# A change to a kernel

A Trainium2 kernel in Tile. Each change is traced through the code before it is run; then its result is given, and at the end why.

## The inputs

From the reference program:

~~~python
kernel_name = 'mk_adj_seq_d1_adj_256_870abe'
def setup_inputs(seed: int = 0):
    np.random.seed(seed)
    _w = jnp.asarray
    def _rec_inputs():
        import jax
        import jax.numpy as jnp
        _gk = jax.random.key(seed)
        x = -9.806e-05 + 1 * jax.random.normal(jax.random.fold_in(_gk, 1), (16, 1024, 256), jnp.float32)
        _a = jax.random.bernoulli(jax.random.fold_in(_gk, 2), 0.00390625, (1024, 1024))
        _a = jnp.logical_or(_a, jnp.swapaxes(_a, -1, -2))
        _a = jnp.logical_or(_a, jnp.eye(1024, dtype=bool))
        _af = _a.astype(jnp.float32)
        _af = _af * jax.random.uniform(jax.random.fold_in(_gk, 3), (1024, 1024), jnp.float32, 0.05, 0.189921)
        adj = _af
        return x, adj
    x, adj = _rec_inputs()
    def _L0_gnn_setup():
        import jax, jax.numpy as jnp
        import numpy as np
        B, C, D = (16, 128, 256)
        key = jax.random.key(seed)
        ks = jax.random.split(key, 12)
        s = 0.05
        return {'h_t': jax.random.normal(ks[0], (B, C, D), jnp.float32), 'A_a': jax.random.normal(ks[1], (C, C), jnp.float32) * s, 'A_m': jax.random.normal(ks[2], (C, C), jnp.float32) * s, 'W1': jax.random.normal(ks[3], (2 * D, D), jnp.float32) * s, 'b1': jax.random.normal(ks[4], (D,), jnp.float32) * s, 'W2': jax.random.normal(ks[5], (D, 1), jnp.float32) * s, 'b2': jax.random.normal(ks[6], (1,), jnp.float32) * s, 'Wa': jax.random.normal(ks[7], (D, D), jnp.float32) * s, 'ba': jax.random.normal(ks[8], (D,), jnp.float32) * s, 'Wm': jax.random.normal(ks[9], (D, D), jnp.float32) * s, 'bm': jax.random.normal(ks[10], (D,), jnp.float32) * s, 'beta1': jnp.float32(1.0), 'beta2': jnp.float32(1.0), 'beta3': jnp.float32(1.0)}
    _L0_gnn_all = _L0_gnn_setup()
    _L0_gnn_in = {k: v for k, v in _L0_gnn_all.items() if k in ('W1', 'b1', 'W2', 'b2', 'Wa', 'ba', 'Wm', 'bm', 'beta1', 'beta2', 'beta3', )}
    del _L0_gnn_all
    return {
        "x": x,
        "adj": adj,
        "L0_gnn_W1": _L0_gnn_in["W1"],
        "L0_gnn_b1": _L0_gnn_in["b1"],
        "L0_gnn_W2": _L0_gnn_in["W2"],
        "L0_gnn_b2": _L0_gnn_in["b2"],
        "L0_gnn_Wa": _L0_gnn_in["Wa"],
        "L0_gnn_ba": _L0_gnn_in["ba"],
        "L0_gnn_Wm": _L0_gnn_in["Wm"],
        "L0_gnn_bm": _L0_gnn_in["bm"],
        "L0_gnn_beta1": _L0_gnn_in["beta1"],
        "L0_gnn_beta2": _L0_gnn_in["beta2"],
        "L0_gnn_beta3": _L0_gnn_in["beta3"],
    }
~~~

## The kernel

This version passes the check below.

~~~python
from contextlib import ExitStack
import concourse.bass as bass
import concourse.tile as tile
from concourse import bass_isa, mybir
from concourse._compat import with_exitstack
from concourse.masks import make_identity
FP = mybir.dt.float32
FR = mybir.dt.float32r
I32 = mybir.dt.int32
AF = mybir.ActivationFunctionType
ALU = mybir.AluOpType
AX = mybir.AxisListType
P = 128
@with_exitstack
def kernel_body(
    ctx: ExitStack,
    tc: tile.TileContext,
    x: bass.AP,
    xT: bass.AP,
    adj: bass.AP,
    adjT: bass.AP,
    W1: bass.AP,
    b1: bass.AP,
    W2: bass.AP,
    b2: bass.AP,
    Wa: bass.AP,
    ba: bass.AP,
    Wm: bass.AP,
    bm: bass.AP,
    beta1: bass.AP,
    beta2: bass.AP,
    beta3: bass.AP,
    out: bass.AP,
):
    nc = tc.nc
    B, N, D = x.shape
    NT = N // P
    DC = D // P
    GB = 4
    NG = B // GB
    GD = GB * D
    W = 64
    NW = P // W
    TW = 5
    E = TW * P
    S = 24
    RC = 5 + S
    BIG = float(N * N)
    assert D == 256 and DC == 2 and NW == 2 and S % 8 == 0
    const = ctx.enter_context(tc.tile_pool(name="const", bufs=1))
    dram = ctx.enter_context(tc.tile_pool(name="dram", bufs=1, space=bass.MemoryType.DRAM))
    table = [dram.tile([N, 2 * GD], FP, name=f"table{g}") for g in range(NG)]
    who = [dram.tile([P, E], FP, name=f"who{w}") for w in range(NT * NW)]
    adj_flat = adjT.rearrange("v (u one) -> (v u) one", one=1)
    x_rows = x.rearrange("b n d -> n b d")
    xT_rows = xT.rearrange("b (c p) n -> p (b c) n", p=P)
    def load_rows(src, n, name):
        t = const.tile([P, n], FP, name=name)
        nc.scalar.dma_start(t, bass.AP(tensor=src.tensor, offset=src.offset, ap=[[0, P], [1, n]]))
        return t
    def load_weights(src, name):
        t = const.tile([P, DC, D], FP, name=name)
        nc.scalar.dma_start(t, src.rearrange("(c p) k -> p c k", p=P))
        return t
    w_u = load_weights(W1[0:D], "w_u")
    w_v = load_weights(W1[D:2 * D], "w_v")
    b1_b = load_rows(b1, D, "b1_b")
    w2_b = load_rows(W2, D, "w2_b")
    b2_b = load_rows(b2, 1, "b2_b")
    def iota(shape, pattern, base, step, name):
        t = const.tile(shape, FP, name=name)
        nc.gpsimd.iota(t, pattern=pattern, base=base, channel_multiplier=step,
                       allow_small_or_imprecise_dtypes=True)
        return t
    ident = const.tile([P, P], FP, name="ident")
    make_identity(nc, ident)
    ukey = iota([P, N], [[-1, N]], N, 0, "ukey")
    slot = iota([P, E], [[1, E]], 0, 0, "slot")
    slot_of = iota([P, TW], [[P, TW]], 0, 1, "slot_of")
    nth = iota([P, S], [[1, S]], 0, 0, "nth")
    place = iota([P, W], [[1, W]], 0, 0, "place")
    row = iota([P, 1], [[0, 1]], 0, 1, "row")
    row_of = iota([P, NW, 2, W], [[W, NW], [0, 2], [1, W]], 0, 0, "row_of")
    in_block = iota([P, P], [[1, P]], 0, 0, "in_block")
    mine = const.tile([P, NW, P], FP, name="mine")
    nc.vector.tensor_scalar(mine, row_of.rearrange("p w t v -> p w (t v)"), row, None, ALU.is_equal)
    before = const.tile([P, NW, P], FP, name="before")
    nc.vector.tensor_scalar(before, row_of.rearrange("p w t v -> p w (t v)"), row, None, ALU.is_gt)
    swap = const.tile([P, P], FR, name="swap")
    far = iota([P, NW, W], [[-W, NW], [1, W]], W, 0, "far")
    nc.vector.tensor_scalar(swap, far.rearrange("p w v -> p (w v)"), row, None, ALU.is_equal)
    late = const.tile([P, 1], FP, name="late")
    nc.vector.tensor_scalar(late, row, float(W), None, ALU.is_ge)
    nc.vector.tensor_scalar(before[:, 1, :], before[:, 1, :], late, None, ALU.mult)
    ahead = const.tile([P, NW, W], FP, name="ahead")
    for w in range(NW):
        nc.vector.tensor_copy(ahead[:, w, :], before[:, w, :W])
    uidx = const.tile([P, NT * NW, TW], I32, name="uidx")
    vidx = const.tile([P, NT * NW, TW], I32, name="vidx")
    val = const.tile([P, NT * NW, TW], FP, name="val")
    onehot = const.tile([P, NT * NW, TW, W], mybir.dt.bfloat16, name="onehot")
    thr = const.tile([P, NT], FP, name="thr")
    rest = const.tile([P, NT], FP, name="rest")
    nc.gpsimd.memset(val, 0.0)
    turns = const.tile([P, NT + 1], I32, name="turns")
    main = ctx.enter_context(ExitStack())
    gat = main.enter_context(tc.tile_pool(name="gat", bufs=1))
    one = main.enter_context(tc.tile_pool(name="one", bufs=1))
    big = main.enter_context(tc.tile_pool(name="big", bufs=2))
    pvp = main.enter_context(tc.tile_pool(name="pvp", bufs=NT))
    wk = main.enter_context(tc.tile_pool(name="wk", bufs=3))
    psc = main.enter_context(tc.tile_pool(name="psc", bufs=2, space=bass.MemoryType.PSUM))
    psa = main.enter_context(tc.tile_pool(name="psa", bufs=1, space=bass.MemoryType.PSUM))
    psm = main.enter_context(tc.tile_pool(name="psm", bufs=2, space=bass.MemoryType.PSUM))
    def small(name):
        return psm.tile([P, 512], FP, name="misc")
    def aside(vt):
        return psc.tile([P, GD], FP, name="pc") if vt < EARLY else small("pl")
    def lists(vt):
        adj_b = big.tile([P, N], FP, name="adj_b", bufs=2)
        nc.sync.dma_start(adj_b, adjT[vt * P:(vt + 1) * P, :])
        yield
        R = wk.tile([P, RC], FP, name="R", bufs=2)
        top = R[:, 5:5 + S]
        count = wk.tile([P, 1], FP, name="count", bufs=2)
        key = big.tile([P, N], FP, name="key", bufs=2)
        nc.vector.scalar_tensor_tensor(key, adj_b, 0.0, ukey, ALU.not_equal, ALU.mult)
        nc.scalar.activation(adj_b, key, AF.Sign, accum_out=count)
        for s in range(0, S, 8):
            yield
            nc.vector.max(top[:, s:s + 8], key)
            if s + 8 < S:
                nc.vector.scalar_tensor_tensor(key, key, top[:, s + 7:s + 8], key, ALU.is_lt, ALU.mult)
        used = wk.tile([P, S], FP, name="used", bufs=2)
        nc.vector.tensor_scalar(used, top, 0.0, None, ALU.is_gt, ALU.add, accum_out=R[:, 0:1])
        nc.vector.memset(R[:, 1:2], 0.0)
        nc.vector.tensor_scalar(R[:, 2:3], row, float(N), float(vt * P * N), ALU.mult, ALU.add)
        nc.vector.memset(R[:, 3:4], 1.0)
        nc.vector.scalar_tensor_tensor(R[:, 4:5], late, -float(W), row, ALU.mult, ALU.add)
        yield
        pw = aside(vt)
        for w in range(NW):
            nc.tensor.matmul(pw[:, w * RC:(w + 1) * RC], mine[:, w, :], R, start=True, stop=True)
        for w in range(NW):
            nc.tensor.matmul(pw[:, NW * RC + w:NW * RC + w + 1], before[:, w, :], R[:, 0:1], start=True, stop=True)
        nc.tensor.matmul(pw[:, NW * RC + NW:NW * RC + NW + 1], ahead.rearrange("p w v -> p (w v)"), R[:, 0:1],
                         start=True, stop=True)
        yield
        Rw = wk.tile([P, NW * RC + NW + 1], FP, name="Rw", bufs=2)
        nc.vector.tensor_copy(Rw, pw[:, :NW * RC + NW + 1])
        held = wk.tile([P, 1], FP, name="held", bufs=2)
        nc.vector.tensor_scalar(held, Rw[:, NW * RC + NW:], -1.0, float(E), ALU.mult, ALU.add)
        nc.vector.tensor_scalar(held, held, 0.0, R[:, 0:1], ALU.max, ALU.min)
        nc.vector.tensor_tensor(rest[:, vt:vt + 1], count, held, ALU.subtract)
        none = wk.tile([P, 1], FP, name="none", bufs=2)
        nc.vector.tensor_scalar(none, held, 0.0, float(N + 1), ALU.is_equal, ALU.mult)
        nc.vector.tensor_scalar(held, held, -1.0, None, ALU.add)
        last = wk.tile([P, 1], FP, name="last", bufs=2)
        nc.vector.scalar_tensor_tensor(used, nth, held, top, ALU.is_equal, ALU.mult, accum_out=last)
        nc.vector.tensor_tensor(thr[:, vt:vt + 1], last, none, ALU.add)
        for w in range(NW):
            i = vt * NW + w
            Rv = Rw[:, w * RC:(w + 1) * RC]
            first = Rw[:, NW * RC + w:NW * RC + w + 1]
            nc.vector.tensor_tensor(Rv[:, 0:1], Rv[:, 0:1], first, ALU.add)
            nc.vector.tensor_copy(Rv[:, 1:2], first)
            early = wk.tile([P, E], FP, name="early", bufs=1)
            nc.vector.tensor_scalar(early, slot, Rv[:, 0:1], None, ALU.is_lt)
            mark = big.tile([P, E], FR, name="made", bufs=1)
            nc.vector.scalar_tensor_tensor(mark, slot, first, early, ALU.is_ge, ALU.mult)
            nc.sync.dma_start(who[i], mark.bitcast(FP))
            yield
            pe = aside(vt)
            for j in range(TW):
                nc.tensor.matmul(pe[:, j * RC:(j + 1) * RC], mark[0:W, j * P:(j + 1) * P].bitcast(FP), Rv[0:W, :],
                                 start=True, stop=True)
            yield
            L = wk.tile([P, TW, RC], FP, name="L", bufs=2)
            nc.vector.tensor_copy(L, pe[:, :TW * RC].rearrange("p (j r) -> p j r", r=RC))
            s_of = wk.tile([P, TW], FP, name="s_of", bufs=2)
            nc.vector.tensor_tensor(s_of, slot_of, L[:, :, 1], ALU.subtract)
            eq = wk.tile([P, TW, S], FP, name="eq", bufs=2)
            nc.vector.tensor_tensor(eq, nth.unsqueeze(1).to_broadcast([P, TW, S]),
                                    s_of.unsqueeze(2).to_broadcast([P, TW, S]), ALU.is_equal)
            nc.vector.tensor_tensor(eq, eq, L[:, :, 5:], ALU.mult)
            k_of = wk.tile([P, TW], FP, name="k_of", bufs=2)
            nc.vector.tensor_reduce(k_of, eq, AX.X, ALU.add)
            nc.vector.tensor_scalar(uidx[:, i, :], k_of, -1.0, float(N), ALU.mult, ALU.add)
            nc.vector.tensor_tensor(k_of, L[:, :, 2], k_of, ALU.subtract)
            nc.vector.scalar_tensor_tensor(k_of, L[:, :, 3], -BIG, k_of, ALU.mult, ALU.add)
            nc.vector.tensor_scalar(vidx[:, i, :], k_of, BIG + N, None, ALU.add)
            nc.vector.tensor_tensor(onehot[:, i], place.unsqueeze(1).to_broadcast([P, TW, W]),
                                    L[:, :, 4:5].to_broadcast([P, TW, W]), ALU.is_equal)
            yield
            for j in range(TW):
                nc.gpsimd.indirect_dma_start(
                    out=val[:, i, j:j + 1], out_offset=None, in_=adj_flat,
                    in_offset=bass.IndirectOffsetOnAxis(ap=vidx[:, i, j:j + 1], axis=0),
                    bounds_check=N * N - 1, oob_is_err=False)
    def count_rest():
        longest = const.tile([P, NT], FP, name="longest")
        nc.gpsimd.partition_all_reduce(longest, rest, P, bass_isa.ReduceOp.max)
        most = const.tile([P, 1], FP, name="most")
        nc.vector.tensor_reduce(most, longest, AX.X, ALU.max)
        nc.vector.tensor_copy(turns[:, :NT], longest)
        nc.vector.tensor_copy(turns[:, NT:], most)
    due = {}
    def after(step, f):
        due.setdefault(step, []).append(f)
    pv = {}
    def rows(g, nt, now):
        hT = big.tile([P, GB, DC, P], FP, name="hT")
        nc.sync.dma_start(hT.rearrange("p b c n -> p (b c) n"),
                          xT_rows[:, g * GB * DC:(g + 1) * GB * DC, nt * P:(nt + 1) * P])
        step = yield
        nc.sync.dma_start(table[g][nt * P:(nt + 1) * P, GD:].rearrange("n (b d) -> n b d", b=GB),
                          x_rows[nt * P:(nt + 1) * P, g * GB:(g + 1) * GB, :])
        tab = one.tile([P, GD], FP, name="tab")
        for h in range(2):
            k = slice(2 * h * D, (2 * h + 2) * D)
            for wt in (w_u, w_v):
                p = small("p")
                for bb in range(2):
                    for c in range(DC):
                        nc.tensor.matmul(p[:, bb * D:(bb + 1) * D], hT[:, 2 * h + bb, c, :], wt[:, c, :],
                                         start=(c == 0), stop=(c == DC - 1))
                if wt is w_u:
                    nc.scalar.copy(tab[:, k], p)
                    if h == 1:
                        nc.sync.dma_start(table[g][nt * P:(nt + 1) * P, :GD], tab)
                else:
                    def keep(h=h, k=k, p=p):
                        if h == 0:
                            pv[g, nt] = pvp.tile([P, GD], FP, name="pv")
                        nc.vector.tensor_tensor(pv[g, nt][:, k].rearrange("p (b d) -> p b d", b=2),
                                                p.rearrange("p (b d) -> p b d", b=2),
                                                b1_b.unsqueeze(1).to_broadcast([P, 2, D]), ALU.add)
                    if now:
                        keep()
                    else:
                        after(step + 1, keep)
                if h == 0 or wt is w_u:
                    step = yield
    cuts = {}
    def halves(g, vt):
        top = one.tile([P, GD], FR, name="top")
        nc.scalar.copy(top, pv[g, vt])
        yield
        X = cuts[g, vt] = big.tile([P, NW, GD], FR, name="X")
        low = one.tile([P, GD], FR, name="low")
        nc.vector.tensor_tensor(low, pv[g, vt], top.bitcast(FP), ALU.subtract)
        for w in range(NW):
            s = slice(w * W, (w + 1) * W)
            nc.scalar.copy(X[s, w, :], pv[g, vt][s])
            yield
        for h in range(2):
            k = slice(2 * h * D, (2 * h + 2) * D)
            pl = small("pl")
            nc.tensor.matmul(pl, swap, low[:, k], start=True, stop=True)
            for w in range(NW):
                s = slice((1 - w) * W, (2 - w) * W)
                nc.scalar.copy(X[s, w, k], pl[s])
            yield
        del pv[g, vt]
    NF = 5
    fetched = []
    for i in range(NF):
        t = gat.tile([P, 2 * GD], FP, name=f"fetched{i}")
        nc.gpsimd.memset(t, 0.0)
        fetched.append(t)
    def chain(*gens):
        for gen in gens:
            yield from gen
    EARLY = 4
    engines = mybir.EngineType
    main.enter_context(tc.manual_schedule(
        engines={engines.PE, engines.DVE, engines.Activation, engines.Pool, engines.SP}))
    first = chain(*[rows(0, nt, True) for nt in range(NT)])
    pair = [lists(0), lists(1)]
    next(pair[0])
    next(first)
    next(pair[1])
    nxt = 2
    parts = None
    for m in range(4 * NT):
        try:
            first.send(None)
        except StopIteration:
            pass
        if m == 4:
            parts = halves(0, 0)
        if parts:
            next(parts, None)
        for i in range(2):
            if m < 2 and i == 1:
                continue
            if pair[i] and next(pair[i], 0) == 0:
                pair[i] = lists(nxt) if nxt < EARLY else None
                nxt += 1
                if pair[i]:
                    next(pair[i])
    for i in range(2):
        for _ in pair[i] or ():
            pass
    w_a = load_weights(Wa, "w_a")
    w_m = load_weights(Wm, "w_m")
    bias = load_rows(bm, D, "bias")
    ba_b = load_rows(ba, D, "ba_b")
    be1 = load_rows(beta1, 1, "be1")
    be2 = load_rows(beta2, 1, "be2")
    be3 = load_rows(beta3, 1, "be3")
    nc.vector.tensor_scalar(ba_b, ba_b, be2, None, ALU.mult)
    nc.vector.scalar_tensor_tensor(bias, bias, be3, ba_b, ALU.mult, ALU.add)
    nc.vector.tensor_scalar(w_a, w_a, be2, None, ALU.mult)
    nc.vector.tensor_scalar(w_m, w_m, be3, None, ALU.mult)
    T = TW * NW
    BS = NG * NT
    def where(n):
        k, s = divmod(n, T)
        g, vt = divmod(k, NT)
        w, j = divmod(s, TW)
        return k, g, vt, w, j
    marks, pcs, accs, hbs, LTs, lefts = {}, {}, {}, {}, {}, {}
    def fetch(n):
        k, g, vt, w, j = where(n)
        nc.gpsimd.indirect_dma_start(
            out=fetched[n % NF], out_offset=None, in_=table[g],
            in_offset=bass.IndirectOffsetOnAxis(ap=uidx[:, vt * NW + w, j:j + 1], axis=0),
            bounds_check=N - 1, oob_is_err=False)
    def load_mark(q):
        marks[q] = big.tile([P, E], FR, name="mark")
        nc.sync.dma_start(marks[q].bitcast(FP), who[q % (NT * NW)])
    def expand(n):
        k, g, vt, w, j = where(n)
        pcs[n] = psc.tile([P, GD], FP, name="pc")
        for h in range(2):
            c = slice(2 * h * D, (2 * h + 2) * D)
            nc.tensor.matmul(pcs[n][:, c], marks[n // TW][:, j * P:(j + 1) * P], cuts[g, vt][:, w, c],
                             start=True, stop=True)
    def left_adj(n):
        k, g, vt, w, j = where(n)
        i = vt * NW + w
        lefts[n] = wk.tile([P, GB, 2, W], FP, name="left")
        nc.scalar.activation(lefts[n][:, :, w, :], onehot[:, i, j, :].unsqueeze(1).to_broadcast([P, GB, W]),
                             AF.Copy, scale=val[:, i, j:j + 1])
    def gate(n):
        k, g, vt, w, j = where(n)
        t = big.tile([P, GB, D], FP, name="t")
        nc.vector.tensor_tensor(t, fetched[n % NF][:, :GD].rearrange("p (b d) -> p b d", b=GB),
                                pcs.pop(n).rearrange("p (b d) -> p b d", b=GB), ALU.add)
        sc = wk.tile([P, GB], FP, name="sc")
        for b in range(GB):
            nc.vector.scalar_tensor_tensor(t[:, b, :], t[:, b, :], 0.0, w2_b,
                                           ALU.max, ALU.mult, accum_out=sc[:, b:b + 1])
        gt = wk.tile([P, GB], FP, name="gt")
        nc.scalar.activation(gt, sc, AF.Sigmoid, bias=b2_b)
        for b in range(GB):
            nc.scalar.activation(lefts[n][:, b, 1 - w, :], lefts[n][:, b, w, :], AF.Copy, scale=gt[:, b:b + 1])
    def aggregate(n):
        k, g, vt, w, j = where(n)
        if j == 0:
            accs[n // TW] = psa.tile([P, GB, D], FP, name="acc")
        left, f = lefts.pop(n), fetched[n % NF]
        for b in range(GB):
            nc.tensor.matmul(accs[n // TW][:, b, :], left[:, b].rearrange("p k v -> p (k v)"),
                             f[:, GD + b * D:GD + (b + 1) * D],
                             start=(j == 0 and b % 2 == 0), stop=(j == TW - 1), skip_group_check=True)
    def window_end(q, step):
        k, w = divmod(q, NW)
        ev = one.tile([P, GB, D], FP, name="ev")
        nc.scalar.copy(ev, accs.pop(q))
        m0, a0 = w * W, (1 - w) * W
        def times_h():
            nc.vector.tensor_tensor(ev[m0:m0 + W], ev[m0:m0 + W], hbs[k][m0:m0 + W], ALU.mult)
        after(step + 1, times_h)
        def turn_over():
            if w == 0:
                LTs[k] = one.tile([P, GB * DC, 2, P], FP, name="LT")
            LT = LTs[k]
            for q in range(2):
                pt = small("pt")
                for i in range(4):
                    b, c = divmod(q * 4 + i, DC)
                    nc.tensor.transpose(pt[:, i * P:(i + 1) * P], ev[:, b, c * P:(c + 1) * P], ident)
                src = pt.rearrange("p (i s) -> p i s", i=4)
                nc.scalar.copy(LT[:, q * 4:q * 4 + 4, 0, w * W:(w + 1) * W], src[:, :, m0:m0 + W])
                nc.scalar.copy(LT[:, q * 4:q * 4 + 4, 1, w * W:(w + 1) * W], src[:, :, a0:a0 + W])
        return turn_over
    def block_end(k, step):
        g, vt = divmod(k, NT)
        hb = hbs[k]
        after(step + 1, lambda: nc.vector.scalar_tensor_tensor(
            hb, hb, be1, bias.unsqueeze(1).to_broadcast([P, GB, D]), ALU.mult, ALU.add))
        for h in range(2):
            pz = small("pz")
            for bb in range(2):
                b = 2 * h + bb
                for i, wt in enumerate((w_m, w_a)):
                    for c in range(DC):
                        nc.tensor.matmul(pz[:, bb * D:(bb + 1) * D], LTs[k][:, b * DC + c, i, :], wt[:, c, :],
                                         start=(i == 0 and c == 0), stop=(i == 1 and c == DC - 1))
                if bb == 0:
                    step = yield
            def add(h=h, pz=pz):
                nc.vector.tensor_tensor(hb[:, 2 * h:2 * h + 2, :], pz.rearrange("p (b d) -> p b d", b=2),
                                        hb[:, 2 * h:2 * h + 2, :], ALU.add)
                if h == 1:
                    nc.sync.dma_start(out[g * GB:(g + 1) * GB, vt * P:(vt + 1) * P, :].rearrange("b p d -> p b d"), hb)
            after(step + 1, add)
            step = yield
        del hbs[k], LTs[k]
    more = chain(*[lists(vt) for vt in range(EARLY, NT)])
    turn = end = parts = None
    ahead_rows = chain(*[rows(1, nt, False) for nt in range(NT)])
    next(ahead_rows)
    load_mark(0)
    for n in range(2):
        expand(n)
    left_adj(0)
    for n in range(NF):
        fetch(n)
    total = BS * T
    for n in range(total + T):
        k, s = divmod(n, T)
        g, vt = divmod(k, NT)
        if s == 0:
            if k < BS:
                hbs[k] = big.tile([P, GB, D], FP, name="h_blk")
                nc.sync.dma_start(hbs[k], x_rows[vt * P:(vt + 1) * P, g * GB:(g + 1) * GB, :])
            parts = halves(*divmod(k + 1, NT)) if k + 1 < BS else None
        if s == 5 and vt == NT - 1 and g + 2 < NG:
            ahead_rows = chain(*[rows(g + 2, nt, False) for nt in range(NT)])
            next(ahead_rows)
        if n % TW == 0 and n + TW < total:
            load_mark(n // TW + 1)
        if 1 <= n <= total:
            aggregate(n - 1)
            if n - 1 + NF < total:
                fetch(n - 1 + NF)
        if n < total:
            gate(n)
            if n + 1 < total:
                left_adj(n + 1)
        for f in due.pop(n, ()):
            f()
        if n % TW == 0 and 1 <= n <= total:
            turn = window_end(n // TW - 1, n)
        if n < total:
            next(more, None)
        if s in (2, 8) and turn:
            turn()
            turn = None
        if s == 3 and k > 0:
            end = block_end(k - 1, n)
            next(end)
        elif s in (4, 5, 6) and k > 0:
            end.send(n)
            if s == 6:
                next(end, None)
        if parts and s >= 1:
            next(parts, None)
        if ahead_rows and not (s >= 5 and vt == NT - 1) and (s in (0, 1, 7, 9) or s == 8 and vt % 2):
            try:
                ahead_rows.send(n)
            except StopIteration:
                ahead_rows = None
        if n + 2 < total:
            expand(n + 2)
        if n == 60:
            count_rest()
    assert not due and next(more, None) is None
    main.close()
    any_left = nc.values_load(turns[0:1, NT:NT + 1], min_val=0, max_val=N,
                              skip_runtime_bounds_check_because="a count of at most N")
    with tc.If(any_left > 0):
        with ExitStack() as s2:
            fb = s2.enter_context(tc.tile_pool(name="fb", bufs=1))
            fw = s2.enter_context(tc.tile_pool(name="fw", bufs=2))
            fps = s2.enter_context(tc.tile_pool(name="fps", bufs=1, space=bass.MemoryType.PSUM))
            for vt in range(NT):
                hb = fb.tile([P, B, D], FP, name="fb_h")
                nc.sync.dma_start(hb, x_rows[vt * P:(vt + 1) * P, :, :])
                pvb = fb.tile([P, B, D], FP, name="fb_pv")
                for b in range(B):
                    hT = fw.tile([P, DC, P], FP, name="fb_hT")
                    nc.sync.dma_start(hT, xT_rows[:, b * DC:(b + 1) * DC, vt * P:(vt + 1) * P])
                    pp = fps.tile([P, D], FP, name="fb_pp")
                    for c in range(DC):
                        nc.tensor.matmul(pp, hT[:, c, :], w_v[:, c, :], start=(c == 0), stop=(c == DC - 1))
                    nc.vector.tensor_tensor(pvb[:, b, :], pp, b1_b, ALU.add)
                adj_b = fb.tile([P, N], FP, name="fb_adj")
                nc.sync.dma_start(adj_b, adjT[vt * P:(vt + 1) * P, :])
                key = fb.tile([P, N], FP, name="fb_key")
                nc.vector.scalar_tensor_tensor(key, adj_b, 0.0, ukey, ALU.not_equal, ALU.mult)
                nc.vector.scalar_tensor_tensor(key, key, thr[:, vt:vt + 1], key, ALU.is_lt, ALU.mult)
                am = fb.tile([P, 2, B, D], FP, name="fb_am")
                nc.vector.memset(am, 0.0)
                f = fb.tile([P, 2 * GD], FP, name="fb_f")
                nc.vector.memset(f, 0.0)
                n_turns = nc.values_load(turns[0:1, vt:vt + 1], min_val=0, max_val=N,
                                         skip_runtime_bounds_check_because="a count of at most N")
                with tc.For_i(0, n_turns, 1):
                    top = fw.tile([P, 8], FP, name="fb_top")
                    nc.vector.max(top, key)
                    idx = fw.tile([P, 1], I32, name="fb_idx")
                    nc.vector.tensor_scalar(idx, top[:, 0:1], -1.0, float(N), ALU.mult, ALU.add)
                    v1 = fw.tile([P, 1], FP, name="fb_val")
                    pick = fw.tile([P, N], FP, name="fb_pick", bufs=1)
                    nc.vector.scalar_tensor_tensor(pick, ukey, top[:, 0:1], adj_b, ALU.is_equal, ALU.mult,
                                                   accum_out=v1)
                    nc.vector.scalar_tensor_tensor(key, key, top[:, 0:1], key, ALU.is_lt, ALU.mult)
                    for g in range(NG):
                        nc.gpsimd.indirect_dma_start(
                            out=f, out_offset=None, in_=table[g],
                            in_offset=bass.IndirectOffsetOnAxis(ap=idx, axis=0),
                            bounds_check=N - 1, oob_is_err=False)
                        sc = fw.tile([P, GB], FP, name="fb_sc")
                        for b in range(GB):
                            hid = fw.tile([P, D], FP, name="fb_hid")
                            nc.vector.tensor_tensor(hid, f[:, b * D:(b + 1) * D], pvb[:, g * GB + b, :], ALU.add)
                            nc.vector.scalar_tensor_tensor(hid, hid, 0.0, w2_b, ALU.max, ALU.mult,
                                                           accum_out=sc[:, b:b + 1])
                        wt = fw.tile([P, GB], FP, name="fb_wt")
                        nc.scalar.activation(wt, sc, AF.Sigmoid, bias=b2_b)
                        nc.vector.tensor_scalar(wt, wt, v1, None, ALU.mult)
                        for b in range(GB):
                            hu = f[:, GD + b * D:GD + (b + 1) * D]
                            gb = g * GB + b
                            nc.vector.scalar_tensor_tensor(am[:, 0, gb, :], hu, v1, am[:, 0, gb, :],
                                                           ALU.mult, ALU.add)
                            nc.vector.scalar_tensor_tensor(am[:, 1, gb, :], hu, wt[:, b:b + 1], am[:, 1, gb, :],
                                                           ALU.mult, ALU.add)
                nc.vector.tensor_tensor(am[:, 0], am[:, 0], hb, ALU.mult)
                ob = out[:, vt * P:(vt + 1) * P, :].rearrange("b p d -> p b d")
                nc.sync.dma_start(hb, ob)
                for b in range(B):
                    pt = fps.tile([P, 2, DC, P], FP, name="fb_pt")
                    lt = fw.tile([P, 2, DC, P], FP, name="fb_lt")
                    for k in range(2):
                        for c in range(DC):
                            nc.tensor.transpose(pt[:, k, c, :], am[:, k, b, c * P:(c + 1) * P], ident)
                    nc.vector.tensor_copy(lt, pt)
                    pz = fps.tile([P, D], FP, name="fb_pz")
                    for k, w in enumerate((w_m, w_a)):
                        for c in range(DC):
                            nc.tensor.matmul(pz, lt[:, k, c, :], w[:, c, :],
                                             start=(k == 0 and c == 0), stop=(k == 1 and c == DC - 1))
                    nc.vector.tensor_tensor(hb[:, b, :], pz, hb[:, b, :], ALU.add)
                nc.sync.dma_start(ob, hb)
_W = ["W1", "b1", "W2", "b2", "Wa", "ba", "Wm", "bm", "beta1", "beta2", "beta3"]
_OUTS = [((16, 1024, 256), "float32")]
def kernel(**inputs):
    import numpy as _np
    import concourse.bacc as _bacc
    import concourse.tile as _tile
    from concourse import mybir as _mybir
    from concourse.bass_utils import run_bass_kernel_spmd as _run
    nc = _bacc.Bacc("TRN2", target_bir_lowering=False, num_devices=1)
    x, adj = _np.asarray(inputs["x"]), _np.asarray(inputs["adj"])
    laid = {"x": x, "xT": x.transpose(0, 2, 1), "adj": adj, "adjT": adj.T}
    for name in _W:
        a = _np.asarray(inputs["L0_gnn_" + name])
        laid[name] = a if name in ("W1", "Wa", "Wm") else a.reshape(-1)
    arrays, args = {}, []
    for name, a in laid.items():
        a = _np.ascontiguousarray(a)
        arrays[f"in_{name}_dram"] = a
        args.append(nc.dram_tensor(f"in_{name}_dram", a.shape, _mybir.dt.from_np(a.dtype), kind="ExternalInput").ap())
    for i, (shape, dtype) in enumerate(_OUTS):
        dt = _mybir.dt.from_np(_np.dtype(dtype))
        args.append(nc.dram_tensor(f"out_{i}_dram", shape, dt, kind="ExternalOutput").ap())
    with _tile.TileContext(nc) as tc:
        kernel_body(tc, *args)
    r = _run(nc, [arrays], core_ids=[0])
    return r.results[0]["out_0_dram"]
~~~

## The check

Each version is built for the chip and then run in the instruction-level simulator with its race detector on. The run must end, and the outputs must be finite and agree with the reference within bounds. A version can fail by a data race, a semaphore race, a deadlock, NaN or inf, wrong values, a read of memory that it has not written, or a refusal by the build. The simulator fills memory that was never written with NaN and refuses most reads of bytes that still belong to an earlier tile. Tile gives a tile its slot at its first write; tiles of one tag take their slots in the order in which the code first writes them, while other ready work may be reordered; a deadlock over slots is found when the kernel is built. The race detector takes semaphore waits and drains, with what follows from them, as order. Queue order serves between TensorE's matmuls and transposes, except in the row-tile case below; on another engine it does not order a compute instruction's write after an earlier compute instruction's read, whatever the distance. It also counts as data races, when nothing orders them, two engines on one PSUM bank and 32-partition quadrant, reads included; two matmuls from different row tiles of one tiling mode into one bank and quadrant; and two Pool instructions in which different Q7 cores both read or both write the same 16 partitions, the cores being counted from each operand's start partition. A wait on an engine's compute instruction covers its earlier compute instructions. Most reads of SBUF or PSUM bytes last written under another tensor's name are refused, padding included.

## Change 1, to the kernel above

~~~diff
--- before.py
+++ after.py
@@ -74,14 +74,18 @@
         return t
     ident = const.tile([P, P], FP, name="ident")
     make_identity(nc, ident)
-    ukey = iota([P, N], [[-1, N]], N, 0, "ukey")
+    ones = const.tile([P, 2], FP, name="ones")
+    nc.vector.memset(ones[:, 0:1], 1.0)
+    nc.vector.memset(ones[:, 1:2], -1.0)
+    ukey = const.tile([P, N], FP, name="ukey")
+    nc.vector.tensor_tensor_scan(ukey, ones[:, 0:1].to_broadcast([P, N]), ones[:, 1:2].to_broadcast([P, N]),
+                                 float(N + 1), ALU.mult, ALU.add)
     slot = iota([P, E], [[1, E]], 0, 0, "slot")
     slot_of = iota([P, TW], [[P, TW]], 0, 1, "slot_of")
     nth = iota([P, S], [[1, S]], 0, 0, "nth")
     place = iota([P, W], [[1, W]], 0, 0, "place")
     row = iota([P, 1], [[0, 1]], 0, 1, "row")
     row_of = iota([P, NW, 2, W], [[W, NW], [0, 2], [1, W]], 0, 0, "row_of")
-    in_block = iota([P, P], [[1, P]], 0, 0, "in_block")
     mine = const.tile([P, NW, P], FP, name="mine")
     nc.vector.tensor_scalar(mine, row_of.rearrange("p w t v -> p w (t v)"), row, None, ALU.is_equal)
     before = const.tile([P, NW, P], FP, name="before")
@@ -117,15 +121,15 @@
     def aside(vt):
         return psc.tile([P, GD], FP, name="pc") if vt < EARLY else small("pl")
     def lists(vt):
-        adj_b = big.tile([P, N], FP, name="adj_b", bufs=2)
-        nc.sync.dma_start(adj_b, adjT[vt * P:(vt + 1) * P, :])
+        key = big.tile([P, N], FP, name="key", bufs=2)
+        nc.sync.dma_start(key, adjT[vt * P:(vt + 1) * P, :])
         yield
         R = wk.tile([P, RC], FP, name="R", bufs=2)
         top = R[:, 5:5 + S]
         count = wk.tile([P, 1], FP, name="count", bufs=2)
-        key = big.tile([P, N], FP, name="key", bufs=2)
-        nc.vector.scalar_tensor_tensor(key, adj_b, 0.0, ukey, ALU.not_equal, ALU.mult)
-        nc.scalar.activation(adj_b, key, AF.Sign, accum_out=count)
+        unread = one.tile([P, N], mybir.dt.bfloat16, name="unread")
+        nc.vector.scalar_tensor_tensor(key, key, 0.0, ukey, ALU.not_equal, ALU.mult)
+        nc.scalar.activation(unread, key, AF.Sign, accum_out=count)
         for s in range(0, S, 8):
             yield
             nc.vector.max(top[:, s:s + 8], key)
@@ -147,7 +151,7 @@
                          start=True, stop=True)
         yield
         Rw = wk.tile([P, NW * RC + NW + 1], FP, name="Rw", bufs=2)
-        nc.vector.tensor_copy(Rw, pw[:, :NW * RC + NW + 1])
+        nc.scalar.copy(Rw, pw[:, :NW * RC + NW + 1])
         held = wk.tile([P, 1], FP, name="held", bufs=2)
         nc.vector.tensor_scalar(held, Rw[:, NW * RC + NW:], -1.0, float(E), ALU.mult, ALU.add)
         nc.vector.tensor_scalar(held, held, 0.0, R[:, 0:1], ALU.max, ALU.min)
@@ -168,15 +172,15 @@
             nc.vector.tensor_scalar(early, slot, Rv[:, 0:1], None, ALU.is_lt)
             mark = big.tile([P, E], FR, name="made", bufs=1)
             nc.vector.scalar_tensor_tensor(mark, slot, first, early, ALU.is_ge, ALU.mult)
+            yield
             nc.sync.dma_start(who[i], mark.bitcast(FP))
-            yield
             pe = aside(vt)
             for j in range(TW):
                 nc.tensor.matmul(pe[:, j * RC:(j + 1) * RC], mark[0:W, j * P:(j + 1) * P].bitcast(FP), Rv[0:W, :],
                                  start=True, stop=True)
             yield
             L = wk.tile([P, TW, RC], FP, name="L", bufs=2)
-            nc.vector.tensor_copy(L, pe[:, :TW * RC].rearrange("p (j r) -> p j r", r=RC))
+            nc.scalar.copy(L, pe[:, :TW * RC].rearrange("p (j r) -> p j r", r=RC))
             s_of = wk.tile([P, TW], FP, name="s_of", bufs=2)
             nc.vector.tensor_tensor(s_of, slot_of, L[:, :, 1], ALU.subtract)
             eq = wk.tile([P, TW, S], FP, name="eq", bufs=2)
@@ -207,61 +211,64 @@
     due = {}
     def after(step, f):
         due.setdefault(step, []).append(f)
-    pv = {}
-    def rows(g, nt, now):
-        hT = big.tile([P, GB, DC, P], FP, name="hT")
-        nc.sync.dma_start(hT.rearrange("p b c n -> p (b c) n"),
-                          xT_rows[:, g * GB * DC:(g + 1) * GB * DC, nt * P:(nt + 1) * P])
+    pv, hTs = {}, {}
+    def load_hT(k):
+        g, nt = divmod(k, NT)
+        if g < NG:
+            hTs[k] = big.tile([P, GB, DC, P], FP, name="hT")
+            nc.sync.dma_start(hTs[k].rearrange("p b c n -> p (b c) n"),
+                              xT_rows[:, g * GB * DC:(g + 1) * GB * DC, nt * P:(nt + 1) * P])
+    def rows(k):
+        g, nt = divmod(k, NT)
         step = yield
-        nc.sync.dma_start(table[g][nt * P:(nt + 1) * P, GD:].rearrange("n (b d) -> n b d", b=GB),
-                          x_rows[nt * P:(nt + 1) * P, g * GB:(g + 1) * GB, :])
-        tab = one.tile([P, GD], FP, name="tab")
+        load_hT(k + 1)
+        nc.scalar.dma_start(table[g][nt * P:(nt + 1) * P, GD:].rearrange("n (b d) -> n b d", b=GB),
+                            x_rows[nt * P:(nt + 1) * P, g * GB:(g + 1) * GB, :])
+        hT = hTs.pop(k)
+        tab = big.tile([P, GD], FP, name="tab")
         for h in range(2):
-            k = slice(2 * h * D, (2 * h + 2) * D)
+            c = slice(2 * h * D, (2 * h + 2) * D)
             for wt in (w_u, w_v):
                 p = small("p")
                 for bb in range(2):
-                    for c in range(DC):
-                        nc.tensor.matmul(p[:, bb * D:(bb + 1) * D], hT[:, 2 * h + bb, c, :], wt[:, c, :],
-                                         start=(c == 0), stop=(c == DC - 1))
+                    for i in range(DC):
+                        nc.tensor.matmul(p[:, bb * D:(bb + 1) * D], hT[:, 2 * h + bb, i, :], wt[:, i, :],
+                                         start=(i == 0), stop=(i == DC - 1))
                 if wt is w_u:
-                    nc.scalar.copy(tab[:, k], p)
+                    nc.scalar.copy(tab[:, c], p)
                     if h == 1:
-                        nc.sync.dma_start(table[g][nt * P:(nt + 1) * P, :GD], tab)
+                        after(step + 1, lambda: nc.sync.dma_start(table[g][nt * P:(nt + 1) * P, :GD], tab))
                 else:
-                    def keep(h=h, k=k, p=p):
+                    def keep(h=h, c=c, p=p):
                         if h == 0:
-                            pv[g, nt] = pvp.tile([P, GD], FP, name="pv")
-                        nc.vector.tensor_tensor(pv[g, nt][:, k].rearrange("p (b d) -> p b d", b=2),
+                            pv[k] = pvp.tile([P, GD], FP, name="pv")
+                        nc.vector.tensor_tensor(pv[k][:, c].rearrange("p (b d) -> p b d", b=2),
                                                 p.rearrange("p (b d) -> p b d", b=2),
                                                 b1_b.unsqueeze(1).to_broadcast([P, 2, D]), ALU.add)
-                    if now:
-                        keep()
-                    else:
-                        after(step + 1, keep)
+                    after(step + 1, keep)
                 if h == 0 or wt is w_u:
                     step = yield
     cuts = {}
-    def halves(g, vt):
+    def halves(k):
         top = one.tile([P, GD], FR, name="top")
-        nc.scalar.copy(top, pv[g, vt])
+        nc.scalar.copy(top, pv[k])
         yield
-        X = cuts[g, vt] = big.tile([P, NW, GD], FR, name="X")
+        X = cuts[k] = big.tile([P, NW, GD], FR, name="X")
         low = one.tile([P, GD], FR, name="low")
-        nc.vector.tensor_tensor(low, pv[g, vt], top.bitcast(FP), ALU.subtract)
+        nc.vector.tensor_tensor(low, pv[k], top.bitcast(FP), ALU.subtract)
         for w in range(NW):
             s = slice(w * W, (w + 1) * W)
-            nc.scalar.copy(X[s, w, :], pv[g, vt][s])
+            nc.scalar.copy(X[s, w, :], pv[k][s])
             yield
         for h in range(2):
-            k = slice(2 * h * D, (2 * h + 2) * D)
+            c = slice(2 * h * D, (2 * h + 2) * D)
             pl = small("pl")
-            nc.tensor.matmul(pl, swap, low[:, k], start=True, stop=True)
+            nc.tensor.matmul(pl, swap, low[:, c], start=True, stop=True)
             for w in range(NW):
                 s = slice((1 - w) * W, (2 - w) * W)
-                nc.scalar.copy(X[s, w, k], pl[s])
+                nc.scalar.copy(X[s, w, c], pl[s])
             yield
-        del pv[g, vt]
+        del pv[k]
     NF = 5
     fetched = []
     for i in range(NF):
@@ -275,33 +282,34 @@
     engines = mybir.EngineType
     main.enter_context(tc.manual_schedule(
         engines={engines.PE, engines.DVE, engines.Activation, engines.Pool, engines.SP}))
-    first = chain(*[rows(0, nt, True) for nt in range(NT)])
+    def do(step):
+        for f in due.pop(step, ()):
+            f()
     pair = [lists(0), lists(1)]
     next(pair[0])
-    next(first)
+    load_hT(0)
     next(pair[1])
-    nxt = 2
+    all_rows = chain(*[rows(k) for k in range(NG * NT)])
+    next(all_rows)
+    made = 2
     parts = None
-    for m in range(4 * NT):
-        try:
-            first.send(None)
-        except StopIteration:
-            pass
-        if m == 4:
-            parts = halves(0, 0)
+    m = -4 * NT
+    while m < 0 or any(pair):
+        if m < 0:
+            all_rows.send(m - 10)
+        if m == 4 - 4 * NT:
+            parts = halves(0)
         if parts:
             next(parts, None)
         for i in range(2):
-            if m < 2 and i == 1:
-                continue
-            if pair[i] and next(pair[i], 0) == 0:
-                pair[i] = lists(nxt) if nxt < EARLY else None
-                nxt += 1
+            if pair[i] and not (m < 2 - 4 * NT and i == 1) and next(pair[i], 0) == 0:
+                pair[i] = lists(made) if made < EARLY else None
+                made += 1
                 if pair[i]:
                     next(pair[i])
-    for i in range(2):
-        for _ in pair[i] or ():
-            pass
+        do(m - 10)
+        m += 1
+    do(m - 10)
     w_a = load_weights(Wa, "w_a")
     w_m = load_weights(Wm, "w_m")
     bias = load_rows(bm, D, "bias")
@@ -335,7 +343,7 @@
         pcs[n] = psc.tile([P, GD], FP, name="pc")
         for h in range(2):
             c = slice(2 * h * D, (2 * h + 2) * D)
-            nc.tensor.matmul(pcs[n][:, c], marks[n // TW][:, j * P:(j + 1) * P], cuts[g, vt][:, w, c],
+            nc.tensor.matmul(pcs[n][:, c], marks[n // TW][:, j * P:(j + 1) * P], cuts[k][:, w, c],
                              start=True, stop=True)
     def left_adj(n):
         k, g, vt, w, j = where(n)
@@ -404,16 +412,17 @@
             def add(h=h, pz=pz):
                 nc.vector.tensor_tensor(hb[:, 2 * h:2 * h + 2, :], pz.rearrange("p (b d) -> p b d", b=2),
                                         hb[:, 2 * h:2 * h + 2, :], ALU.add)
-                if h == 1:
-                    nc.sync.dma_start(out[g * GB:(g + 1) * GB, vt * P:(vt + 1) * P, :].rearrange("b p d -> p b d"), hb)
             after(step + 1, add)
+            if h == 1:
+                after(step + 2, lambda: nc.sync.dma_start(
+                    out[g * GB:(g + 1) * GB, vt * P:(vt + 1) * P, :].rearrange("b p d -> p b d"), hb))
             step = yield
         del hbs[k], LTs[k]
     more = chain(*[lists(vt) for vt in range(EARLY, NT)])
     turn = end = parts = None
-    ahead_rows = chain(*[rows(1, nt, False) for nt in range(NT)])
-    next(ahead_rows)
+    pieces = 4 * NT
     load_mark(0)
+    load_mark(1)
     for n in range(2):
         expand(n)
     left_adj(0)
@@ -427,11 +436,8 @@
             if k < BS:
                 hbs[k] = big.tile([P, GB, D], FP, name="h_blk")
                 nc.sync.dma_start(hbs[k], x_rows[vt * P:(vt + 1) * P, g * GB:(g + 1) * GB, :])
-            parts = halves(*divmod(k + 1, NT)) if k + 1 < BS else None
-        if s == 5 and vt == NT - 1 and g + 2 < NG:
-            ahead_rows = chain(*[rows(g + 2, nt, False) for nt in range(NT)])
-            next(ahead_rows)
-        if n % TW == 0 and n + TW < total:
+            parts = halves(k + 1) if k + 1 < BS else None
+        if n % TW == TW - 2 and n + TW < total:
             load_mark(n // TW + 1)
         if 1 <= n <= total:
             aggregate(n - 1)
@@ -441,8 +447,7 @@
             gate(n)
             if n + 1 < total:
                 left_adj(n + 1)
-        for f in due.pop(n, ()):
-            f()
+        do(n)
         if n % TW == 0 and 1 <= n <= total:
             turn = window_end(n // TW - 1, n)
         if n < total:
@@ -459,11 +464,12 @@
                 next(end, None)
         if parts and s >= 1:
             next(parts, None)
-        if ahead_rows and not (s >= 5 and vt == NT - 1) and (s in (0, 1, 7, 9) or s == 8 and vt % 2):
+        if pieces < 4 * min(g + 2, NG) * NT and (s in (0, 1, 7, 9) or s == 8 and vt % 2):
+            pieces += 1
             try:
-                ahead_rows.send(n)
+                all_rows.send(n)
             except StopIteration:
-                ahead_rows = None
+                pass
         if n + 2 < total:
             expand(n + 2)
         if n == 60:
~~~

### Trace

**1. The hunks in order.**
- `ukey` changes from an iota to a DVE scan over `ones` ([P, 2]); `in_block` goes.
- `lists`: adjacency lands directly in `key`; Sign output goes to a bf16 `unread` in pool `one`; tag `adj_b` goes.
- The `Rw` and `L` evacuations of PSUM move from DVE to ACT; the `who[i]` store moves behind a yield.
- `rows(k)` takes a flat index. `load_hT(k + 1)` is issued one block ahead, the x half of the table is written from the ACT queue, and `tab` gets two slots. The `tab` store and every `keep` go through `after(step + 1, ...)`.
- `halves(k)` and `cuts[k]` are re-indexed.
- The prelude becomes a `while` over negative `m`, with `do(m - 10)` at the end of its body.
- The `out` store moves one step later.
- `load_mark(1)` joins the prelude, and the loop's load moves to `n % TW == TW - 2`.
- `pieces` counts the row sends.

**2. The scan.** `tensor_tensor_scan(ukey, ones[:, 0:1]..., ones[:, 1:2]..., float(N + 1), ALU.mult, ALU.add)` starts at 1025. Trip 0 gives 1·1025 − 1 = 1024, trip 1 gives 1023, and the last gives 1. The old iota gave N − i, so the values match. Both columns of `ones` are memset first. The two SBUF inputs both start at partition 0, so the quadrant hazard that the Trainium skill describes in "VectorE: DVE Perf Modes" does not apply.

**3. `lists`.** `scalar_tensor_tensor(key, key, 0.0, ukey, not_equal, mult)` works in place at identical addresses and element size. `count` comes from the fp32 accumulator, so the bf16 `unread` affects nothing. The sign of a key is 0 or 1. ACT may read PSUM into SBUF, so both `nc.scalar.copy` calls are legal. `mark` ("made", one slot) is stored and multiplied after the yield. With two generators interleaved, generator 1 may make its `mark` before generator 0 stores its own only if both sit at that yield together.

**4. Can "made" close a cycle?** `pair[0]` enters `lists(0)` at its first yield and receives a `next` on each trip. `pair[1]` skips m = −32 and −31. Their calls therefore differ by two. Call 7 makes mark w=0, call 8 consumes it, call 10 makes mark w=1, and call 11 consumes it. Shifted by two, generator 1 makes marks at generator 0's times 9 and 12 and consumes them at 10 and 13. At time 10, `i == 0` makes a mark before `i == 1` consumes its own from time 9. The DVE write then waits for the PE matmuls and the store of the earlier mark, which come later in the code. Those need `Rv` and `mark`, both already produced by ACT and DVE work ahead of the waiting write. On PE, a `pe` slot wait could lead back. Tag "pc" has two slots: generator 0's earlier `pe` (time 8) was read by ACT at time 9, and generator 1's `pw` (time 8) was read at time 9. No return path to the waiting DVE write is visible, so no cycle follows from these lines.

**5. Row sends in the prelude.** `next(all_rows)` stops `rows(0)` at its first `step = yield`. The sends carry `m - 10`:
- m = −32, step −42: h=0, `w_u`, `tab` first half.
- m = −31, step −41: h=0, `w_v`, `after(-40, keep)`.
- m = −30, step −40: h=1, `w_u`, `after(-39, store tab)`; the trip ends with `do(-40)`, which creates `pv[0]` and writes columns 0 to 511.
- m = −29, step −39: h=1, `w_v`, `after(-38, keep)`; the trip ends with `do(-39)`, which stores `tab`.
- m = −28, step −38: the first piece of `rows(1)`.

Eight blocks of four sends end at m = −1. The last `keep` has key −10, and either the trip at m = 0 or the closing `do(m - 10)` runs it. None is lost.

**6. When does `halves(0)` first read `pv[0]`?** `if m == 4 - 4 * NT` is true at m = −28. `next(parts, None)` follows at once in the same trip and issues `nc.scalar.copy(top, pv[k])` over all 1024 columns. The deferred `keep` for h=1, which writes columns 512 to 1023, has key −38. It is run by `do(m - 10)` at the end of trip m = −28, after both `next(parts)` and the `pair` loop. The old code had `if now: keep()`, so all four pieces were complete before its trip m = 4. The new delay of one step puts the second half's write just behind its reader.

**7. Could anything fill those columns earlier?** `pv[0]` is the first tile of `pvp`, a pool opened before anything in `main` closes. The only writes to it are the two `keep` calls. Dependencies follow trace order, so the late `keep` is tracked as a write after the copy's read and waits for it. `manual_schedule` names ACT and DVE, and no reordering can serve the copy the later value. The read of 512 unwritten columns per partition therefore happens on every schedule. It is ordered, so it is not a race.

**8. What follows from it.** The unwritten columns hold the simulator's NaN. At m = −27, `low = pv - top` would have NaN in columns 512 to 1023. `matmul(pl, swap, low[:, c])` for h=1 would carry it into `X`, then into the gates of block 0. Later blocks are started in the main loop, many steps after their `keep`, so only block 0 is hit.

**9. `load_mark`.** The prelude loads marks 0 and 1, and n = 3 gives `load_mark(3 // 5 + 1)`, so mark 1 is loaded again. `expand(4)`, the last user of mark 0, was issued at n = 2, so that slot can be released. `expand(5)` at the end of n = 3 takes the new tile. n = 8 loads mark 2, and n = 313 loads mark 63, the last. This is redundant but harmless.

**10. `out` and the end.** For k = 32 the `block_end` calls run at n = 323 to 326. `add` is due at 327 and the store at 328, inside the 330 trips, so `assert not due` holds for them. `h_blk` of block k is stored at 10(k+1)+8, before block k+2 loads at 10(k+2).

**11. `hT` and space.** `load_hT(k + 1)` comes at the first send of `rows(k)`, after the last matmul of k − 1, so two slots suffice. Per partition, 8192 bytes of `adj_b` and 512 of `in_block` go, while `unread` (2048), the second `tab` (4096) and `ones` arrive. The sum shrinks.

**12. Weighing.** One fault is certain on every schedule: the ACT copy of `pv[0]` at m = −28 precedes the only write of its upper half. The remaining changes close. The unwritten read comes first and NaN is its consequence, so the forecast is a failure by a read of never-written memory, with a NaN report as the nearest alternative label.

Verdict before the run: it reads memory that it has not written, or goes out of bounds (chance of passing: 4 in 100).

### Result

The version read memory that it had not written, or went out of bounds.

~~~text
RuntimeError: Attempt to read data for sbuf tensor pv_211 (id: 49) accessed memory that's partially uninitialized
~~~

## Trying a fix

Step 6 found it: `sbuf tensor pv_211` is the tile of `pv[0]`, read whole by `nc.scalar.copy(top, pv[k])` at m = −28 while columns 512 to 1023 await the `keep` under key −38. A repair must issue that `keep` first; starting `halves(0)` one trip later suffices.

~~~diff
--- before.py
+++ after.py
@@ -298,5 +298,5 @@
         if m < 0:
             all_rows.send(m - 10)
-        if m == 4 - 4 * NT:
+        if m == 5 - 4 * NT:
             parts = halves(0)
         if parts:
~~~

Both `keep` calls of `pv[0]` are issued by the end of m = −28, and the copy now comes at m = −27. The six resumptions of `halves(0)` end at m = −22, long before `expand(0)`. Its two `pl` tiles come one trip later, beside at most one `p` held for a deferred `keep`, so the two `misc` slots should not close a cycle. The main loop's halves trail their `keep` by many steps. A hidden fault elsewhere is the main risk. Chance of passing: 85 in 100.

The patched version passed the check.

The run confirms that this order passes the check; nothing was run on a chip. The patch cures the fault: both deferred `keep` calls now come before the copy. It gives up one trip of the early start of `halves(0)`, and no deferral. Calling `do(m - 10)` ahead of `if parts:` would also put that `keep` first, but no run tested it. The change's other hunks passed together, not each alone.

## Why change 1 failed

The rule comes from the check and its message: most reads of SBUF or PSUM bytes never written are refused, this copy's among them, even where order between the accesses is kept. Before the change `if now: keep()` wrote within the send itself, so the same start trip was safe.

A chip would be harmed by the code's arithmetic (not run): `top` would hold leftover bytes and `low`, computed one trip later from the written `pv`, their difference from the true values. `X` would carry a wrong correction into the gates of block 0.

The trace in hindsight. Step 6 decided it, on the counts of step 5. The call numbers of step 4 hold when the priming `next(pair[0])` before the loop is counted as call 1; counted by trips of the loop alone, each is one lower. The overlap at time 10 is real, and the patched version keeps it, which settles that doubt about a deadlock for the checker.

To carry over. When a change defers a write through a step-keyed queue, write down the trip in which its key is run, and where in that trip, then compare it with the trip, and the place in that trip, at which the consumer first reads the bytes.
